# A change to a kernel

A Trainium2 kernel in raw Bass. Each change is traced through the code before it is run; then its result is given, and at the end why.

## The inputs

From the reference program:

~~~python
kernel_name = 'mk_adj_ffn_d1_adj_r2_e8e964'
~~~

The reference program's inputs, by name, type and shape:

~~~text
x: float32 [32, 256, 128]
adj: float32 [32, 256, 256]
nodemask: float32 [32, 256]
L0_gnn_W: float32 [128, 128]
L0_gnn_b: float32 [128]
L0_gnn_a1: float32 [128]
L0_gnn_a2: float32 [128]
L0_gnn_att_b: float32 []
L0_ffn_gate_w: float32 [128, 16]
L0_ffn_gate_b: float32 [16]
L0_ffn_w1: float32 [16, 128, 256]
L0_ffn_b1: float32 [16, 256]
L0_ffn_w2: float32 [16, 256, 128]
L0_ffn_b2: float32 [16, 128]
L0_ffn_gamma: float32 [128]
L0_ffn_beta: float32 [128]
~~~

## The kernel

This version passes the check below. Parts that the changes do not touch are left out, as marked.

~~~python
from contextlib import ExitStack
import concourse.bass as bass
from concourse import mybir
F32 = mybir.dt.float32
BF16 = mybir.dt.bfloat16
I32 = mybir.dt.int32
U32 = mybir.dt.uint32
ALU = mybir.AluOpType
ACT = mybir.ActivationFunctionType
AX = mybir.AxisListType.X
P = 128
D = 128
GRAPHS, NODES = 32, 256
TPG = NODES // P
PAIRS = GRAPHS // 2
RSQRT_BITS = 0x5F3759DF
GUESS_BITS = RSQRT_BITS - (1 << 30) - (1 << 22)
TPP = 2 * TPG
TILES = GRAPHS * TPG
TOKENS = GRAPHS * NODES
XCHUNKS = ((0, 4), (4, 8)) + tuple((lo, lo + 8) for lo in range(8, TILES, 8))
EARLY_X = 3
TPX = max(hi - lo for lo, hi in XCHUNKS)
EXPERTS, HID, TOPK = 16, 256, 2
assert EXPERTS == PAIRS
FC = HID // P
BT = 256
TPB = BT // P
ITEMS = TOKENS * TOPK
FULL = (ITEMS - EXPERTS * (BT - 1)) // BT + 1
TAILS = (ITEMS - FULL * BT) // P + EXPERTS - 1
UNITS = FULL + TAILS
AHEAD = FULL - TAILS
ORDER = tuple(range(AHEAD)) + tuple(b for i in range(TAILS) for b in (AHEAD + i, FULL + i))
IN_RING = 11
RING = 4
OUT_RING = 8
CAP = TOKENS + P
PAD_ROW = EXPERTS * CAP
RES, TO, WEIGHT = D, 2 * D, 2 * D + 1
RW = 2 * D + 2
HA = D + 2
W2_AT = TPG * HA
GT = 4
GROUPS = TILES // GT
CRING = 4
GOT_RING = 6
STORE_LAG = 3
CBANKS = 4
LOOP_FROM, LOOP_TO = 4, PAIRS - 2
SCATTERS = TPP * TOPK
EPS = 1e-5
def begun(turn, ago=1):
    return not isinstance(turn, int) or turn >= ago
def tiles_of(u):
    return TPB if ORDER[u] < FULL else 1
def sent(u, ring):
    return sum(tiles_of(v) for v in range(u % ring, u + 1, ring))
def valid(pair):
    return not isinstance(pair, int) or 0 <= pair < PAIRS
def build(nc, x, adj, nodemask, gnn_w, gnn_b, gnn_a1, gnn_a2, att_b, gate_w, gate_b, w1, w2, b1, b2, gamma, beta, out):
    ctx = ExitStack()
    with ctx:
        def sb(name, shape, dt=F32):
            return ctx.enter_context(nc.sbuf_tensor(name, shape, dt))
        def sem(name):
            return ctx.enter_context(nc.semaphore(name))
        sorted_x = nc.dram_tensor("sorted_x", (PAD_ROW + P, RW), F32, kind="Internal").ap()
        b2_even = nc.dram_tensor("b2_even", (EXPERTS, D), F32, kind="Internal").ap()
        token_y = nc.dram_tensor("token_y", (TOKENS * TOPK, D), F32, kind="Internal").ap()
        ident_aug = sb("ident_aug", [P, HA])
        ident = ident_aug[:, 0:P]
        before = sb("before", [P, P], BF16)
# ... lines 74 to 81 left out
        neg_half = sb("neg_half", [P, TPX])
        eps_t = sb("eps_t", [P, 1])
        w_raw = sb("w_raw", [D, D])
        w_less = sb("w_less", [D, D])
# ... lines 86 to 97 left out
        gate_aug = sb("gate_aug", [P, 2, EXPERTS])
        gamma_bc = sb("gamma_bc", [P, D])
        beta_bc = sb("beta_bc", [P, D])
        mask_t = sb("mask_t", [P, TILES])
# ... lines 102 to 128 left out
        chosen = sb("chosen", [P, TPP, EXPERTS], BF16)
        count = sb("count", [P, EXPERTS])
        row_of = sb("row_of", [P, TPP, EXPERTS])
        picked = sb("picked", [P, TPP, TOPK, EXPERTS])
        rows = sb("rows", [P, 2, TPP, TOPK], I32)
        cnt_i = sb("cnt_i", [P, 2, EXPERTS], I32)
        held = sb("held", [P, EXPERTS])
        nblk = sb("nblk", [P, 2, EXPERTS])
        last_blk = sb("last_blk", [P, 2, EXPERTS])
        taken = sb("taken", [P, EXPERTS])
        start_row = sb("start_row", [P, 2, EXPERTS])
        past = sb("past", [P, 2, EXPERTS])
        picks = sb("picks", [P, 2, 2, EXPERTS])
        blk = sb("blk", [P, 2, 6])
        entry = sb("entry", [P, 2, 2])
        tab = sb("tab", [1, 2 * P], I32)
        fill_row = sb("fill_row", [P, EXPERTS], I32)
        xb = sb("xb", [P, IN_RING, TPB, RW])
        w2_sb = sb("w2_sb", [P, EXPERTS, FC * D])
        w1_sb = sb("w1_sb", [P, IN_RING, HID])
        b1_sb = sb("b1_sb", [P, FC, EXPERTS])
        b2_bc = sb("b2_bc", [P, EXPERTS, D])
        xbT = sb("xbT", [P, RING, BT])
        hid = sb("hid", [P, RING, FC, BT])
        yb = sb("yb", [P, OUT_RING, TPB, D])
        w2_raw = w1_sb[:, 0:2, :]
        centre = hid[:, 0, 0, 0:P]
        b2_raw = hid[:, 1, 0, 0:EXPERTS]
        b2_less = hid[0:EXPERTS, 2, 0, 0:D]
        got = sb("got", [P, GOT_RING, GT, TOPK, D])
        squares = sb("squares", [P, 2, GT, D])
        rs3 = sb("rs3", [P, CRING, 3, GT])
        z = sb("z", [P, CRING, GT, D])
        psum = ctx.enter_context(nc.psum_tensor("psum", [P, 8, 512], F32))
        xT_ps, adjT_ps, h_ps, s1_ps, agg_ps, route_ps = (
            psum[:, 0, :], psum[:, 1:3, :], psum[:, 3, :], psum[:, 4, :], psum[:, 5:7, :], psum[:, 7, :])
        agg_v = agg_ps[:, :, 0:TPG * (D + 1)].rearrange("p g (t c) -> p g t c", c=D + 1)
        h_v = h_ps[:, 0:TPG * HA].rearrange("p (t c) -> p t c", c=HA)
        gate_v = route_ps[:, 0:TPP * EXPERTS].rearrange("p (t e) -> p t e", e=EXPERTS)
        rank_v = route_ps[:, TPP * EXPERTS:2 * TPP * EXPERTS].rearrange("p (t e) -> p t e", e=EXPERTS)
        total_v = route_ps[:, 2 * TPP * EXPERTS:(2 * TPP + 1) * EXPERTS]
        weights_in, consts_in, late_in = sem("weights_in"), sem("consts_in"), sem("late_in")
        w2_in = [sem(f"w2_in{p}") for p in range(2)]
        b2_ready, b2_kept = sem("b2_ready"), sem("b2_kept")
        const_done, gate_ready = sem("const_done"), sem("gate_ready")
        pool_step, dve_step = sem("pool_step"), sem("dve_step")
        setup_pe, setup_dve = sem("setup_pe"), sem("setup_dve")
        x_in = [sem(f"x_in{c}") for c in range(len(XCHUNKS))]
        adj_in_s = [sem(f"adj_in{p}") for p in range(2)]
        stats1, rstd1_done, xn_done = sem("stats1"), sem("rstd1_done"), sem("xn_done")
        xT_done, xT_copied = sem("xT_done"), sem("xT_copied")
        adjT_g, h_g, s1_done, h_sb_g, sig_g, att_g = (
            sem("adjT_g"), sem("h_g"), sem("s1_done"), sem("h_sb_g"), sem("sig_g"), sem("att_g"))
        agg_g, xmid_done = sem("agg_g"), sem("xmid_done")
        rstd2_done, xn2_done, xrow_done = sem("rstd2_done"), sem("xn2_done"), sem("xrow_done")
        x_kept = sem("x_kept")
        x2T_done, x2T_copied, gate_done = sem("x2T_done"), sem("x2T_copied"), sem("gate_done")
        chosen_done, rank_done, ranks_used, rows_done = (
            sem("chosen_done"), sem("rank_done"), sem("ranks_used"), sem("rows_done"))
        scattered = [sem(f"scattered{p}") for p in range(2)]
        fill_done, table_cols, table_ps, table_done, filled = (
            sem("fill_done"), sem("table_cols"), sem("table_ps"), sem("table_done"), sem("filled"))
        unit_in = [sem(f"unit_in{q}") for q in range(IN_RING)]
        w1_in = [sem(f"w1_in{q}") for q in range(IN_RING)]
        xbT_ps_done, xbT_done, l1_done, hid_done, l2_done, yb_done = (
            sem("xbT_ps_done"), sem("xbT_done"), sem("l1_done"), sem("hid_done"), sem("l2_done"), sem("yb_done"))
        yb_out = [sem(f"yb_out{q}") for q in range(OUT_RING)]
        b1_in, b2_in = sem("b1_in"), sem("b2_in")
        got_in = [sem(f"got_in{q}") for q in range(GOT_RING)]
        summed, squared, square_sums, std_done, z_done, res_done = (
            sem("summed"), sem("squared"), sem("square_sums"), sem("std_done"), sem("z_done"), sem("res_done"))
        res_out = [sem(f"res_out{q}") for q in range(CRING)]
        pool_passed, dve_passed, sp_passed = sem("pool_passed"), sem("dve_passed"), sem("sp_passed")
        def free_after(i, slot):
            return 16 * SCATTERS * ((i - slot) // 2)
        x_v = x.rearrange("g (p t) c -> p g (t c)", t=TPG)
        out_v = out.rearrange("g (p t) c -> p g (t c)", t=TPG)
        adj_v = adj.rearrange("g (p t) n -> g p (t n)", t=TPG)
        token_v = token_y.rearrange("(g p t k) c -> p g (t k c)", p=P, t=TPG, k=TOPK)
        block = ctx.enter_context(nc.Block())
        def load_x(engine, c):
            lo, hi = XCHUNKS[c]
            engine.dma_start(xmid[:, lo:hi, :].rearrange("p (g t) c -> p g (t c)", t=TPG), x_v[:, lo // TPG:hi // TPG, :]).then_inc(x_in[c], 16)
        def load_w1(engine, u):
            e = engine.value_load(tab[0:1, P + ORDER[u]:P + ORDER[u] + 1], min_val=0, max_val=EXPERTS - 1)
            engine.dma_start(w1_sb[:, u % IN_RING, :], w1[bass.ds(e, 1), :, :].rearrange("a p c -> p (a c)")
                             ).then_inc(w1_in[u % IN_RING], 16)
        @block.sync
        def _(sp):
            for dst, src in ((w_raw[:, :], gnn_w), (vec[:, 0:1], gnn_a1.rearrange("(p a) -> p a", a=1)),
                             (vec[:, 1:2], gnn_a2.rearrange("(p a) -> p a", a=1)),
                             (vec[:, 2:3], gnn_b.rearrange("(p a) -> p a", a=1)),
                             (h_bias[:, 0:D], gnn_b.rearrange("(a c) -> a c", a=1)),
                             (att_b_sb[:, :], att_b.rearrange("(a c) -> a c", a=1)), (b2_raw, b2)):
                sp.dma_start(dst, src).then_inc(weights_in, 16)
            sp.dma_start(mask_rows[:, :], nodemask).then_inc(consts_in, 16)
            def load_adj(i):
                for p in range(2):
                    if begun(i):
                        sp.wait_ge(adjT_g, 2 * i + p - 1)
                    sp.dma_start(adj_in[:, p, :, :].rearrange("p t n -> p (t n)"), adj_v[2 * i + p, :, :]).then_inc(adj_in_s[p], 16)
            def load_w2(e, slot):
                if begun(e, 2):
                    sp.wait_ge(h_g, 2 * e - 2)
                sp.dma_start(w2_raw[:, slot, :], w2[bass.ds(e, 1), :, :].rearrange("a p c -> p (a c)")
                             ).then_inc(w2_in[slot], 16)
            load_adj(0)
            for dst, src in ((gate_w_sb[:, :], gate_w), (gate_last[:, :], gate_w[D - 1, :].partition_broadcast(P)),
                             (gate_b_bc[:, :], gate_b.partition_broadcast(P)),
                             (gamma_bc[:, :], gamma.partition_broadcast(P)),
                             (beta_bc[:, :], beta.partition_broadcast(P))):
                sp.dma_start(dst, src).then_inc(late_in, 16)
# ... lines 241 to 262 left out
            def load_unit(u):
                q, n = u % IN_RING, tiles_of(u)
                row = sp.value_load(tab[0:1, ORDER[u]:ORDER[u] + 1], min_val=0, max_val=PAD_ROW + P - n * P)
                if u >= IN_RING:
                    v = u - IN_RING
                    sp.wait_ge(yb_out[v % OUT_RING], 16 * sent(v, OUT_RING))
                    sp.sem_inc(sp_passed, 1)
                sp.dma_start(xb[:, q, 0:n, :], sorted_x[bass.ds(row, n * P), :].rearrange("(p t) c -> p t c", t=n)
                             ).then_inc(unit_in[q], 16)
# ... lines 272 to 276 left out
            sp.sem_inc(sp_passed, 1)
            for u in range(UNITS):
                load_unit(u)
            for u in range(UNITS - OUT_RING, UNITS):
                sp.wait_ge(yb_out[u % OUT_RING], 16 * sent(u, OUT_RING))
            sp.sem_inc(sp_passed, 1)
            def load_group(g):
                q = g % GOT_RING
                if g >= GOT_RING:
                    sp.wait_ge(summed, g - GOT_RING + 1)
                sp.dma_start(got[:, q, :, :, :].rearrange("p (g t) k c -> p g (t k c)", t=TPG),
                             token_v[:, g * GT // TPG:(g + 1) * GT // TPG, :]).then_inc(got_in[q], 16)
            for g in range(GROUPS):
                load_group(g)
            for q in range(CRING):
                sp.wait_ge(res_out[q], 16 * GROUPS // CRING)
        @block.gpsimd
        def _(pool):
# ... lines 295 to 300 left out
            g.memset(neg_half[:, :], -0.5).then_inc(const_done, 1)
            g.memset(eps_t[:, :], EPS).then_inc(const_done, 1)
            g.memset(xnT[:, :], 1.0).then_inc(const_done, 1)
            g.memset(xn2T[:, :], 1.0).then_inc(const_done, 1)
# ... lines 305 to 311 left out
            for dst, pattern, base, by_partition in (
# ... lines 313 to 316 left out
                g.iota(dst, pattern=pattern, base=base, channel_multiplier=by_partition,
                       allow_small_or_imprecise_dtypes=True).then_inc(const_done, 1)
            def rstd1_of(c):
                lo, hi = XCHUNKS[c]
                pool.wait_ge(stats1, c + 1)
                g.tensor_scalar(rs1[:, lo:hi], mv1[:, lo:hi, 1], EPS, None, ALU.add).then_inc(pool_step, 1)
                g.tensor_scalar(shift1[:, 0, lo:hi], mv1[:, lo:hi, 0], -1.0, None, ALU.mult).then_inc(pool_step, 1)
                pool.wait_ge(pool_step, 3 + 3 * c + 2)
                g.tensor_tensor(rstd1[:, lo:hi], rs1[:, lo:hi], neg_half[:, 0:hi - lo], ALU.pow).then_inc(pool_step, 1)
                pool.wait_ge(pool_step, 3 + 3 * c + 3)
                g.tensor_tensor(shift1[:, 1, lo:hi], shift1[:, 0, lo:hi], rstd1[:, lo:hi], ALU.mult
                                ).then_inc(rstd1_done, (hi - lo) // TPP)
            def scatter(slot):
                for t in range(TPP):
                    for k in range(TOPK):
                        pool.indirect_dma_start(
                            sorted_x, bass.IndirectOffsetOnAxis(ap=rows[:, slot, t, k:k + 1], axis=0),
                            xrow[:, slot, k, t, :], None).then_inc(scattered[slot], 16)
            def turn(i, slot):
                pool.wait_ge(xrow_done, i + 1)
                pool.wait_ge(rows_done, i + 1)
                pool.sem_inc(pool_passed, 1)
                scatter(slot)
# ... lines 340 to 344 left out
            def send(u):
                q, h = u % IN_RING, u % OUT_RING
                pool.wait_ge(yb_done, u + 1)
                pool.sem_inc(pool_passed, 1)
                for t in range(tiles_of(u)):
                    pool.indirect_dma_start(
                        token_y, bass.IndirectOffsetOnAxis(ap=xb[:, q, t, TO:TO + 1].bitcast(I32), axis=0),
                        yb[:, h, t, :], None, bounds_check=ITEMS - 1, oob_is_err=False).then_inc(yb_out[h], 16)
            for u in range(UNITS):
                send(u)
            def finish(i):
                pool.wait_ge(z_done, i + 1)
                tiles = z[:, i % CRING, :, :]
                g.tensor_tensor(tiles, tiles, xmid[:, i * GT:(i + 1) * GT, :], ALU.add).then_inc(res_done, 1)
            for i in range(GROUPS):
                finish(i)
        @block.scalar
        def _(act):
            for c in range(EARLY_X):
                load_x(act, c)
            def norm1(i):
                act.wait_ge(rstd1_done, i + 1)
                if begun(i):
                    act.wait_ge(xT_done, i)
                for t in range(TPP):
                    tile = bass.ds(i * TPP + t, 1)
                    last = act.activation(xn[:, t, :], xmid[:, tile, :].rearrange("p a c -> p (a c)"), ACT.Identity,
                                          bias=shift1[:, 1, tile], scale=rstd1[:, tile])
                last.then_inc(xn_done, 1)
            def transposed2(i):
                act.wait_ge(x2T_done, i + 1)
                if begun(i):
                    act.wait_ge(gate_done, i)
                act.copy(xn2T[0:D - 1, :], xT_ps[0:D - 1, :]).then_inc(x2T_copied, 1)
            def keep(i, slot):
                if begun(i, 2):
                    act.wait_ge(scattered[slot], free_after(i, slot))
                act.copy(xrow[:, slot, :, :, TO].bitcast(I32), result_row[:, :, bass.ds(i * TPP, TPP)])
                act.copy(xrow[:, slot, 1, :, 0:D], xn2[:, :, :])
                act.copy(xrow[:, slot, 0, :, 0:2 * D].rearrange("p t (a c) -> p t a c", c=D),
                         xn2[:, :, None, :].broadcast_to([P, TPP, 2, D])).then_inc(x_kept, 1)
            def weigh(i, slot):
                act.wait_ge(chosen_done, i + 1)
                for k in range(TOPK):
                    last = act.activation(xrow[:, slot, k, :, WEIGHT], lead[:, :], ACT.Sigmoid, scale=1.0 - 2.0 * k)
                last.then_inc(xrow_done, 1)
            def transposed(i):
                act.wait_ge(xT_done, i + 1)
                if begun(i):
                    act.wait_ge(h_g, 2 * i)
                act.copy(xnT[0:D - 1, :], xT_ps[0:D - 1, :]).then_inc(xT_copied, 1)
            def keep_h(i, p, slot):
                act.wait_ge(h_g, 2 * i + p + 1)
                if begun(i, 2):
                    act.wait_ge(agg_g, 2 * i + p - 3)
                act.copy(h_sb[:, slot, p, :, :], h_v)
                act.copy(w2_sb[:, bass.ds(i, 1), p * D:(p + 1) * D].rearrange("p a c -> p (a c)"), h_ps[:, W2_AT:W2_AT + D]
                         ).then_inc(h_sb_g, 1)
            def sigmoids(i, slot):
                act.wait_ge(s1_done, i + 1)
                for p in range(2):
                    act.wait_ge(h_sb_g, 2 * i + p + 1)
                    if begun(i):
                        act.wait_ge(att_g, 2 * i + p - 1)
                    for t in range(TPG):
                        last = act.activation(sig[:, p, t, :], s1_ps[:, p * NODES:(p + 1) * NODES], ACT.Sigmoid,
                                              bias=h_sb[:, slot, p, t, HA - 1:HA])
                    last.then_inc(sig_g, 1)
            def norm2(i):
                act.wait_ge(rstd2_done, i + 1)
                if begun(i):
                    act.wait_ge(x2T_done, i)
                    act.wait_ge(x_kept, i)
                for t in range(TPP):
                    last = act.activation(xn2[:, t, :], xmid[:, bass.ds(i * TPP + t, 1), :].rearrange("p a c -> p (a c)"),
                                          ACT.Identity, bias=rs2[:, 1, t:t + 1], scale=rs2[:, 0, t:t + 1])
                last.then_inc(xn2_done, 1)
            def turn(m, slot):
# ... lines 423 to 439 left out
            act.wait_ge(const_done, 16)
            act.activation(warm[:, :], eps_t[:, :], ACT.Sigmoid)
            norm1(0)
            transposed(0)
            for m in range(-1, LOOP_FROM):
                turn(m, m % 2)
            with act.Fori(0, (LOOP_TO - LOOP_FROM) // 2) as j:
                for s in range(2):
                    turn(LOOP_FROM + 2 * j + s, (LOOP_FROM + s) % 2)
            for m in range(LOOP_TO, PAIRS + 2):
                turn(m, m % 2)
            act.wait_ge(fill_done, 1)
            for e in range(1, EXPERTS, 2):
                row = act.value_load(fill_row[0:1, e:e + 1], min_val=0, max_val=PAD_ROW - P)
                act.dma_start(sorted_x[bass.ds(row, P), :], pad_rows[:, :]).then_inc(filled, 16)
            def relu(u):
                n = tiles_of(u) * P
                e = bass.ds(act.value_load(tab[0:1, P + ORDER[u]:P + ORDER[u] + 1], min_val=0, max_val=EXPERTS - 1), 1)
                act.wait_ge(l1_done, u + 1)
                if u >= RING:
                    act.wait_ge(l2_done, u - RING + 1)
                for c in range(FC):
                    last = act.activation(hid[:, u % RING, c, 0:n], psum[:, 2 + u % 2, c * BT:c * BT + n], ACT.Relu,
                                          bias=b1_sb[:, c, e])
                last.then_inc(hid_done, 1)
            act.wait_ge(table_done, 1)
            act.wait_ge(b1_in, 16)
            for u in range(UNITS):
                relu(u)
                if u + IN_RING < UNITS:
                    load_w1(act, u + IN_RING)
            def square(g):
                act.wait_ge(summed, g + 1)
                if g >= 2:
                    act.wait_ge(square_sums, g - 1)
                act.activation(squares[:, g % 2, :, :].rearrange("p t c -> p (t c)"), psum[:, g % CBANKS, :], ACT.Square
                               ).then_inc(squared, 1)
            def deviation(g):
                q = g % CRING
                act.wait_ge(square_sums, g + 1)
                act.activation(rs3[:, q, 1, :], rs3[:, q, 0, :], ACT.Sqrt, bias=eps_t[:, :], scale=1.0 / D).then_inc(std_done, 1)
            def store_group(g):
                q = g % CRING
                act.wait_ge(res_done, g + 1)
                act.dma_start(out_v[:, g * GT // TPG:(g + 1) * GT // TPG, :],
                              z[:, q, :, :].rearrange("p (g t) c -> p g (t c)", t=TPG)).then_inc(res_out[q], 16)
            act.activation(warm[:, :], eps_t[:, :], ACT.Sqrt)
            for g in range(GROUPS + 1):
                if g < GROUPS:
                    square(g)
                if g:
                    deviation(g - 1)
                if g >= STORE_LAG:
                    store_group(g - STORE_LAG)
            for g in range(GROUPS + 1 - STORE_LAG, GROUPS):
                store_group(g)
        @block.vector
        def _(dve):
            v = nc.vector
            steps = [0]
            def step(instruction):
                instruction.then_inc(dve_step, 1)
                steps[0] = steps[0] + 1
                return steps[0]
            def setup_weights():
                dve.wait_ge(weights_in, 16 * 7)
                v.tensor_copy(a1_bc[:, :], vec[:, 0:1].broadcast_to([P, P])).then_inc(setup_dve, 1)
                v.tensor_tensor(vec[:, 3:4], vec[:, 0:1], vec[:, 1:2], ALU.add).then_inc(setup_dve, 1)
                v.tensor_scalar(w_less[:, :], w_raw[:, :], w_raw[:, D - 1:D], None, ALU.subtract).then_inc(setup_dve, 1)
                v.memset(h_bias[:, D:D + 1], 1.0).then_inc(setup_dve, 1)
                v.memset(e_last[:, 0:P - 1], 0.0).then_inc(setup_dve, 1)
                v.memset(e_last[:, P - 1:P], 1.0).then_inc(setup_dve, 1)
                dve.wait_ge(const_done, 16)
                v.tensor_copy(ident_aug[:, D + 1:D + 2], vec[:, 1:2]).then_inc(setup_dve, 1)
                v.tensor_scalar(centre, ident[:, :], -1.0 / D, None, ALU.add).then_inc(setup_dve, 1)
                step(v.tensor_copy(count[:, :], first_row[:, :]))
            def setup_projection():
                dve.wait_ge(setup_pe, 1)
                v.tensor_tensor(h_bias[:, D + 1:D + 2], psum[0:1, 3, 0:1], att_b_sb[:, :], ALU.add
                                ).then_inc(setup_dve, 1)
                dve.wait_ge(setup_pe, 2)
                n = step(v.tensor_copy(mask_t[:, :].rearrange("p (g t) -> p t g", t=TPG),
                                       psum[:, 1, 0:TILES].rearrange("p (t g) -> p t g", t=TPG)))
                v.tensor_copy(u1_bc[:, :], psum[:, 2, 0:P]).then_inc(setup_dve, 1)
                dve.wait_ge(setup_pe, 3)
                v.tensor_copy(w_aug[:, :], psum[:, 0, 0:HA]).then_inc(setup_dve, 1)
                dve.wait_ge(dve_step, n)
                step(v.tensor_tensor(mask_sq[:, :], mask_t[:, :], mask_t[:, :], ALU.mult))
                dve.wait_ge(setup_pe, 4)
                v.tensor_copy(b2_less, psum[0:EXPERTS, 7, 0:D]).then_inc(b2_ready, 1)
            def setup_gate():
                dve.wait_ge(late_in, 16 * 5)
                n = step(v.tensor_tensor(gate_aug[:, 0, :], gate_w_sb[:, :], gate_last[:, :], ALU.subtract))
                dve.wait_ge(dve_step, n)
                v.scalar_tensor_tensor(out=gate_aug[:, 1, :], in0=gate_b_bc[:, :], scalar=ident[:, D - 1:D],
                                       in1=gate_aug[:, 0, :], op0=ALU.mult, op1=ALU.add).then_inc(gate_ready, 1)
            def stats_of(c):
                lo, hi = XCHUNKS[c]
                dve.wait_ge(x_in[c], 16)
                if c:
                    dve.wait_ge(stats1, c)
                for t in range(lo, hi):
                    n = step(v.bn_stats(st1[:, t - lo, :], xmid[:, t, :]))
                dve.wait_ge(dve_step, n)
                for t in range(lo, hi):
                    last = v.bn_aggr(mv1[:, t, :], st1[:, t - lo, :])
                last.then_inc(stats1, 1)
            def attend(i, p, t):
                if t == 0:
                    dve.wait_ge(adjT_g, 2 * i + p + 1)
                    dve.wait_ge(sig_g, 2 * i + p + 1)
                last = v.scalar_tensor_tensor(
                    out=att[:, p, t, :], in0=adjT_ps[:, p, t * NODES:(t + 1) * NODES],
                    scalar=mask_t[:, bass.ds((2 * i + p) * TPG + t, 1)], in1=sig[:, p, t, :], op0=ALU.mult, op1=ALU.mult)
                if t == TPG - 1:
                    last.then_inc(att_g, 1)
            def by_graph(cols, i):
                return cols[:, bass.ds(i * TPP, TPP)].rearrange("p (g t) -> p g t", t=TPG)
            def row_numbers(i):
                dve.wait_ge(rank_done, i + 1)
                return step(v.tensor_tensor(row_of[:, :, :], rank_v, count[:, None, :].broadcast_to([P, TPP, EXPERTS]),
                                            ALU.add))
            def pick(n):
                dve.wait_ge(dve_step, n)
                v.tensor_tensor(count[:, :], count[:, :], total_v, ALU.add).then_inc(ranks_used, 1)
                return step(v.tensor_tensor(picked[:, :, :, :], onehot[:, :, :, :],
                                            row_of[:, :, None, :].broadcast_to([P, TPP, TOPK, EXPERTS]), ALU.mult))
            def place(i, slot, n):
                if begun(i, 2):
                    dve.wait_ge(scattered[slot], free_after(i, slot))
                dve.wait_ge(dve_step, n)
                with nc.allow_low_precision(reason="whole numbers below 2**24 are summed in float32, then stored as int32"):
                    v.tensor_reduce(rows[:, slot, :, :], picked[:, :, :, :], axis=AX, op=ALU.add).then_inc(rows_done, 1)
            def residual_and_place(m, slot):
                i, res, put, now = m - 1, valid(m - 1), valid(m - 3), valid(m)
# ... lines 575 to 624 left out
            def half_bits(n):
                dve.wait_ge(dve_step, n)
                return step(v.tensor_scalar(bits[:, 0, :], var_eps[:, :].bitcast(I32), 1, None, ALU.arith_shift_right))
            def first_guess(n):
                dve.wait_ge(dve_step, n)
                return step(v.tensor_scalar(bits[:, 1, :], bits[:, 0, :], -1.0, float(GUESS_BITS), ALU.mult, ALU.add))
            guesses = [bits[:, 1, :].bitcast(F32), newton[:, 2, :], newton[:, 3, :], rs2[:, 0, :]]
            def square(k, n):
                dve.wait_ge(dve_step, n)
                return step(v.tensor_tensor(newton[:, 0, :], guesses[k], guesses[k], ALU.mult))
            def times_variance(n):
                dve.wait_ge(dve_step, n)
                return step(v.tensor_tensor(newton[:, 1, :], newton[:, 0, :], var_eps[:, :], ALU.mult))
            def better_guess(k, n):
                dve.wait_ge(dve_step, n)
                return step(v.scalar_tensor_tensor(out=guesses[k + 1], in0=newton[:, 1, :], scalar=1.5, in1=guesses[k],
                                                   op0=ALU.add, op1=ALU.mult))
            def shift2(n):
                dve.wait_ge(dve_step, n)
                v.scalar_tensor_tensor(out=rs2[:, 1, :], in0=mv2[:, :, 0], scalar=-1.0, in1=rs2[:, 0, :],
                                       op0=ALU.mult, op1=ALU.mult).then_inc(rstd2_done, 1)
            def largest(i):
                dve.wait_ge(gate_done, i + 1)
                dve.sem_inc(dve_passed, 1)
                for t in range(TPP):
                    n = step(v.max(m8[:, t, :], gate_v[:, t, :]))
                return n
            def which(i, n):
                dve.wait_ge(dve_step, n)
                dve.sem_inc(dve_passed, 1)
                for t in range(TPP):
                    n = step(v.max_index(i8[:, t, :], m8[:, t, :], gate_v[:, t, :]))
                if begun(i):
                    dve.wait_ge(xrow_done, i)
                v.tensor_tensor(lead[:, :], m8[:, :, 0], m8[:, :, 1], ALU.subtract)
                return n
            def one_hot(n):
                dve.wait_ge(dve_step, n)
                return step(v.tensor_tensor(
                    onehot[:, :, :, :],
                    i8[:, :, 0:TOPK].rearrange("p t (k a) -> p t k a", a=1).broadcast_to([P, TPP, TOPK, EXPERTS]),
                    iota_e[:, None, None, :].broadcast_to([P, TPP, TOPK, EXPERTS]), ALU.is_equal))
            def choose(n):
                dve.wait_ge(dve_step, n)
                v.tensor_tensor(chosen[:, :, :], onehot[:, :, 0, :], onehot[:, :, 1, :], ALU.add).then_inc(chosen_done, 1)
# ... lines 670 to 697 left out
            def turn(m, slot):
                residual_and_place(m, 1 - slot)
                norm_and_route(m, variance_and_attention(m))
# ... lines 701 to 743 left out
            dve.wait_ge(dve_step, n)
            n = step(v.tensor_scalar(taken[:, :], picks[:, 1, 0, :], 0.0, float(BT), ALU.max, ALU.mult))
            dve.wait_ge(dve_step, n)
            step(v.tensor_copy(start_row[:, 0, :], first_row[:, :]))
# ... lines 748 to 755 left out
            dve.wait_ge(dve_step, n)
            n = step(v.tensor_tensor_scan(last_blk[:, 1, :], ones_f[:, 0:EXPERTS], nblk[:, 1, :], 0.0, ALU.mult, ALU.add))
            dve.wait_ge(dve_step, n)
            n = step(v.tensor_tensor(past[:, :, :], last_blk[:, :, :],
                                     unit_of[:, :, None].broadcast_to([P, 2, EXPERTS]), ALU.is_le))
            dve.wait_ge(dve_step, n)
            step(v.tensor_reduce(blk[:, :, 0], past[:, :, :], axis=AX, op=ALU.add))
            n = step(v.tensor_tensor(picks[:, :, 0, :], past[:, :, :], nblk[:, :, :], ALU.mult))
            dve.wait_ge(dve_step, n)
            n = step(v.tensor_reduce(blk[:, :, 1], picks[:, :, 0, :], axis=AX, op=ALU.add))
            n = step(v.tensor_tensor(picks[:, :, 1, :], iota_e[:, None, :].broadcast_to([P, 2, EXPERTS]),
                                     blk[:, :, 0:1].broadcast_to([P, 2, EXPERTS]), ALU.is_equal))
            dve.wait_ge(dve_step, n)
            n = step(v.tensor_tensor(picks[:, :, 0, :], picks[:, :, 1, :], start_row[:, :, :], ALU.mult))
            dve.wait_ge(dve_step, n)
            step(v.tensor_reduce(blk[:, :, 2], picks[:, :, 0, :], axis=AX, op=ALU.add))
            step(v.tensor_tensor(blk[:, :, 3], unit_of[:, :], blk[:, :, 1], ALU.subtract))
            step(v.tensor_scalar(blk[:, :, 4], blk[:, :, 0], float(EXPERTS), None, ALU.is_lt))
            n = step(v.tensor_scalar(entry[:, :, 1], blk[:, :, 0], float(EXPERTS - 1), None, ALU.min))
            dve.wait_ge(dve_step, n)
            n = step(v.tensor_tensor(blk[:, :, 5], blk[:, :, 3], blk[:, :, 4], ALU.mult))
            dve.wait_ge(dve_step, n)
            n = step(v.scalar_tensor_tensor(out=blk[:, 0, 3:4], in0=blk[:, 0, 5:6], scalar=float(BT), in1=blk[:, 0, 2:3],
                                            op0=ALU.mult, op1=ALU.add))
            n = step(v.scalar_tensor_tensor(out=blk[:, 1, 3:4], in0=blk[:, 1, 5:6], scalar=float(P), in1=blk[:, 1, 2:3],
                                            op0=ALU.mult, op1=ALU.add))
            dve.wait_ge(dve_step, n)
            n = step(v.tensor_scalar(blk[:, :, 1], blk[:, :, 4], -float(PAD_ROW), float(PAD_ROW), ALU.mult, ALU.add))
            dve.wait_ge(dve_step, n)
            step(v.tensor_tensor(entry[:, :, 0], blk[:, :, 3], blk[:, :, 1], ALU.add))
# ... lines 786 to 789 left out
            v.scalar_tensor_tensor(out=blk[:, 1, 0:2], in0=blk[:, 0, 1:3], scalar=blk[:, 0, 0:1], in1=entry[:, 0, :],
                                   op0=ALU.mult, op1=ALU.add).then_inc(table_cols, 1)
            dve.wait_ge(table_ps, 1)
            v.tensor_copy(tab[:, :], psum[0:1, 0, 0:2 * P]).then_inc(table_done, 1)
            def unit_x(u):
                n = tiles_of(u) * P
                dve.wait_ge(xbT_ps_done, u + 1)
                if u >= RING:
                    dve.wait_ge(l1_done, u - RING + 1)
                v.tensor_copy(xbT[:, u % RING, 0:n], psum[:, u % 2, 0:n]).then_inc(xbT_done, 1)
            def unit_y(u):
                q, h, n = u % IN_RING, u % OUT_RING, tiles_of(u)
                e = bass.ds(dve.value_load(tab[0:1, P + ORDER[u]:P + ORDER[u] + 1], min_val=0, max_val=EXPERTS - 1), 1)
                if u >= OUT_RING:
                    dve.wait_ge(yb_out[h], 16 * sent(u - OUT_RING, OUT_RING))
                dve.wait_ge(l2_done, u + 1)
                s = step(v.tensor_tensor(
                    yb[:, h, 0:n, :], psum[:, 4 + u % 2, 0:n * D].rearrange("p (t c) -> p t c", c=D),
                    b2_bc[:, e, :].broadcast_to([P, n, D]), ALU.add))
                dve.wait_ge(dve_step, s)
                for t in range(n):
                    last = v.scalar_tensor_tensor(out=yb[:, h, t, :], in0=yb[:, h, t, :],
                                                  scalar=xb[:, q, t, WEIGHT:WEIGHT + 1],
                                                  in1=xb[:, q, t, RES:RES + D], op0=ALU.mult, op1=ALU.add)
                last.then_inc(yb_done, 1)
            def add_beta(k):
                tiles = xmid[:, bass.ds(k * GT, GT), :]
                v.tensor_tensor(tiles, tiles, beta_bc[:, None, :].broadcast_to([P, GT, D]), ALU.add)
            dve.wait_ge(table_done, 1)
            dve.wait_ge(b2_in, 16)
            for u in range(UNITS + 2):
                if u < UNITS:
                    unit_x(u)
                if u >= 2:
                    unit_y(u - 2)
                if u % 3 == 2 and u // 3 < GROUPS:
                    add_beta(u // 3)
            def add_squares(g):
                dve.wait_ge(squared, g + 1)
                if g >= CRING:
                    dve.wait_ge(std_done, g - CRING + 1)
                v.tensor_reduce(rs3[:, g % CRING, 0, :], squares[:, g % 2, :, :], axis=AX, op=ALU.add).then_inc(square_sums, 1)
            def scale(g):
                q = g % CRING
                dve.wait_ge(std_done, g + 1)
                n = step(v.reciprocal(rs3[:, q, 2, :], rs3[:, q, 1, :]))
                dve.wait_ge(dve_step, n)
                if g >= CRING:
                    dve.wait_ge(res_out[q], 16 * (g // CRING))
                for t in range(GT):
                    last = v.scalar_tensor_tensor(out=z[:, q, t, :], in0=psum[:, g % CBANKS, t * D:(t + 1) * D],
                                                  scalar=rs3[:, q, 2, t:t + 1], in1=gamma_bc[:, :], op0=ALU.mult, op1=ALU.mult)
                last.then_inc(z_done, 1)
            for g in range(GROUPS + 1):
                if g < GROUPS:
                    add_squares(g)
                if g:
                    scale(g - 1)
        @block.tensor
        def _(pe):
            mm, tr = nc.tensor.matmul, nc.tensor.transpose
            pe.wait_ge(const_done, 16)
            pe.wait_ge(setup_dve, 8)
            mm(psum[0:1, 3, 0:1], vec[:, 2:3], vec[:, 3:4], start=True, stop=True).then_inc(setup_pe, 1)
            mm(psum[:, 2, 0:P], w_less[:, :], a1_bc[:, :], start=True, stop=True)
            pe.wait_ge(consts_in, 16)
            for t in range(TPG):
                last = tr(psum[:, 1, t * GRAPHS:(t + 1) * GRAPHS], mask_rows[:, :].rearrange("g (p t) -> g p t", t=TPG)[:, :, t],
                          ident[0:GRAPHS, 0:GRAPHS])
            last.then_inc(setup_pe, 1)
            mm(psum[:, 0, 0:HA], w_less[:, :], ident_aug[:, :], start=True, stop=False)
            pe.wait_ge(setup_dve, 9)
            mm(psum[:, 0, 0:HA], e_last[:, :], h_bias[:, :], start=False, stop=True).then_inc(setup_pe, 1)
            mm(psum[0:EXPERTS, 7, 0:D], b2_raw, centre, start=True, stop=True).then_inc(setup_pe, 1)
            pe.wait_ge(setup_dve, 11)
            def transpose_x(i):
                pe.wait_ge(xn_done, i + 1)
                if begun(i, 4):
                    pe.wait_ge(x2T_copied, i - 3)
                for t in range(TPP):
                    last = tr(xT_ps[:, t * P:(t + 1) * P], xn[:, t, :], ident[:, :])
                last.then_inc(xT_done, 1)
            def transpose_adj(i):
                for p in range(2):
                    pe.wait_ge(adj_in_s[p], 16 * (i + 1))
                    if begun(i):
                        pe.wait_ge(att_g, 2 * i + p - 1)
                    for jt in range(TPG):
                        for it in range(TPG):
                            last = tr(adjT_ps[:, p, jt * NODES + it * P:jt * NODES + (it + 1) * P],
                                      adj_in[:, p, it, :].rearrange("p (j u) -> p j u", u=TPG)[:, :, jt], ident[:, :])
                    last.then_inc(adjT_g, 1)
            def project(i, p, slot):
                if p == 0:
                    pe.wait_ge(xT_copied, i + 1)
                if begun(i) or p:
                    pe.wait_ge(h_sb_g, 2 * i + p)
                for t in range(TPG):
                    c = (p * TPG + t) * P
                    mm(h_v[:, t, :], xnT[:, c:c + P], w_aug[:, :], start=True, stop=True)
                if p == 0:
                    pe.wait_ge(w2_in[slot], 16 * ((i - slot) // 2 + 1))
                mm(h_ps[:, W2_AT:W2_AT + D], w2_raw[:, slot, p * P:(p + 1) * P], centre, start=True, stop=True).then_inc(h_g, 1)
            def project_s1(i):
                if begun(i):
                    pe.wait_ge(sig_g, 2 * i)
                mm(s1_ps, u1_bc[:, :], xnT[:, :], start=True, stop=True).then_inc(s1_done, 1)
            def aggregate(i, slot):
                if begun(i):
                    pe.wait_ge(xmid_done, i)
                for p in range(2):
                    pe.wait_ge(h_sb_g, 2 * i + p + 1)
                    pe.wait_ge(att_g, 2 * i + p + 1)
                    for it in range(TPG):
                        for jt in range(TPG):
                            last = mm(agg_v[:, p, it, :], att[:, p, jt, it * P:(it + 1) * P], h_sb[:, slot, p, jt, 0:D + 1],
                                      start=(jt == 0), stop=(jt == TPG - 1))
                    last.then_inc(agg_g, 1)
            def transpose_x2(i, fronts):
                pe.wait_ge(xn2_done, i + 1)
                pe.wait_ge(xT_copied, fronts)
                for t in range(TPP):
                    last = tr(xT_ps[:, t * P:(t + 1) * P], xn2[:, t, :], ident[:, :])
                last.then_inc(x2T_done, 1)
            def gate(i):
                if not begun(i):
                    pe.wait_ge(gate_ready, 1)
                pe.wait_ge(x2T_copied, i + 1)
                if begun(i):
                    pe.wait_ge(ranks_used, i)
                for t in range(TPP):
                    last = mm(gate_v[:, t, :], xn2T[:, t * P:(t + 1) * P], gate_aug[:, 1, :], start=True, stop=True)
                last.then_inc(gate_done, 1)
            def rank(i):
                pe.wait_ge(chosen_done, i + 1)
                for t in range(TPP):
                    for s in range(t):
                        mm(rank_v[:, t, :], ones[:, :], chosen[:, s, :], start=(s == 0), stop=False)
                    mm(rank_v[:, t, :], before[:, :], chosen[:, t, :], start=(t == 0), stop=True)
                for t in range(TPP):
                    last = mm(total_v, ones[:, :], chosen[:, t, :], start=(t == 0), stop=(t == TPP - 1))
                last.then_inc(rank_done, 1)
            def turn(m, slot):
# ... lines 933 to 958 left out
            pe.wait_ge(table_cols, 1)
            mm(psum[0:1, 0, 0:P], blk[:, 1, 0:1], ident[:, :], start=True, stop=True)
            mm(psum[0:1, 0, P:2 * P], blk[:, 1, 1:2], ident[:, :], start=True, stop=True).then_inc(table_ps, 1)
            pe.wait_ge(table_done, 1)
            def turn_x(u):
                q = u % IN_RING
                pe.wait_ge(unit_in[q], 16 * (u // IN_RING + 1))
                if u >= 2:
                    pe.wait_ge(xbT_done, u - 1)
                for t in range(tiles_of(u)):
                    last = tr(psum[:, u % 2, t * P:(t + 1) * P], xb[:, q, t, 0:D], ident[:, :])
                last.then_inc(xbT_ps_done, 1)
            def layer1(u):
                n = tiles_of(u) * P
                pe.wait_ge(xbT_done, u + 1)
                pe.wait_ge(w1_in[u % IN_RING], 16 * (u // IN_RING + 1))
                if u >= 2:
                    pe.wait_ge(hid_done, u - 1)
                for c in range(FC):
                    last = mm(psum[:, 2 + u % 2, c * BT:c * BT + n],
                              w1_sb[:, u % IN_RING, c * P:(c + 1) * P], xbT[:, u % RING, 0:n],
                              start=True, stop=True)
                last.then_inc(l1_done, 1)
            def layer2(u, e):
                pe.wait_ge(hid_done, u + 1)
                if u >= 2:
                    pe.wait_ge(yb_done, u - 1)
                for t in range(tiles_of(u)):
                    for c in range(FC):
                        last = mm(psum[:, 4 + u % 2, t * D:(t + 1) * D], hid[:, u % RING, c, t * P:(t + 1) * P],
                                  w2_sb[:, e, c * D:(c + 1) * D].rearrange("p a c -> p (a c)"),
                                  start=(c == 0), stop=(c == FC - 1))
                last.then_inc(l2_done, 1)
            def expert_of(u):
                return bass.ds(pe.value_load(tab[0:1, P + ORDER[u]:P + ORDER[u] + 1], min_val=0, max_val=EXPERTS - 1), 1)
            pe.wait_ge(h_sb_g, 2 * PAIRS)
            e1 = e2 = None
            for u in range(UNITS + 2):
                e0 = expert_of(u) if u < UNITS else None
                if u < UNITS:
                    turn_x(u)
                if 1 <= u <= UNITS:
                    layer1(u - 1)
                if u >= 2:
                    layer2(u - 2, e2)
                e1, e2 = e0, e1
            def add_pair(g):
                q, bank = g % GOT_RING, g % CBANKS
                pe.wait_ge(got_in[q], 16 * (g // GOT_RING + 1))
                if g >= CBANKS:
                    pe.wait_ge(z_done, g - CBANKS + 1)
                y_v = psum[:, bank, :].rearrange("p (t c) -> p t c", c=D)
                mm(y_v, ident[:, :], got[:, q, :, 0, :], start=True, stop=False)
                mm(y_v, ident[:, :], got[:, q, :, 1, :], start=False, stop=True).then_inc(summed, 1)
            for g in range(GROUPS):
                add_pair(g)
def kernel(x, adj, nodemask, L0_gnn_W, L0_gnn_b, L0_gnn_a1, L0_gnn_a2, L0_gnn_att_b, L0_ffn_gate_w, L0_ffn_gate_b,
           L0_ffn_w1, L0_ffn_b1, L0_ffn_w2, L0_ffn_b2, L0_ffn_gamma, L0_ffn_beta):
    import numpy as np
    import concourse.bacc as bacc
    from concourse.bass_utils import run_bass_kernel_spmd
    w1, w2 = np.asarray(L0_ffn_w1), np.asarray(L0_ffn_w2)
    w2 = w2.transpose(0, 2, 1)
    b1 = np.asarray(L0_ffn_b1).reshape(EXPERTS, FC, P).transpose(2, 1, 0)
    arrays = dict(
        x=x, adj=adj, nodemask=nodemask, gnn_w=L0_gnn_W, gnn_b=L0_gnn_b, gnn_a1=L0_gnn_a1, gnn_a2=L0_gnn_a2,
        att_b=np.asarray(L0_gnn_att_b).reshape(1), gate_w=L0_ffn_gate_w, gate_b=L0_ffn_gate_b, w1=w1, w2=w2,
        b1=b1, b2=np.asarray(L0_ffn_b2).T,
        gamma=L0_ffn_gamma, beta=L0_ffn_beta)
    arrays = {f"{name}_dram": np.ascontiguousarray(a) for name, a in arrays.items()}
    nc = bacc.Bacc("TRN2", target_bir_lowering=False, num_devices=1)
    args = [nc.dram_tensor(name, a.shape, F32, kind="ExternalInput").ap() for name, a in arrays.items()]
    out = nc.dram_tensor("out_dram", (GRAPHS, NODES, D), F32, kind="ExternalOutput").ap()
    build(nc, *args, out)
    return run_bass_kernel_spmd(nc, [arrays], core_ids=[0]).results[0]["out_dram"]
~~~

## The check

Each version is built for the chip and then run in the instruction-level simulator with its race detector on. The run must end, and the outputs must be finite and agree with the reference within bounds. A version can fail by a data race, a semaphore race, a deadlock, NaN or inf, wrong values, a read of memory that it has not written, or a refusal by the build. The simulator fills memory that was never written with NaN and refuses most reads of bytes that still belong to an earlier tile. The race detector takes semaphore waits and drains, with what follows from them, as order. Queue order serves between TensorE's matmuls and transposes, except in the row-tile case below; on another engine it does not order a compute instruction's write after an earlier compute instruction's read, whatever the distance. It also counts as data races, when nothing orders them, two engines on one PSUM bank and 32-partition quadrant, reads included; two matmuls from different row tiles of one tiling mode into one bank and quadrant; and two Pool instructions in which different Q7 cores both read or both write the same 16 partitions, the cores being counted from each operand's start partition. A wait on an engine's compute instruction covers its earlier compute instructions. Most reads of SBUF or PSUM bytes last written under another tensor's name are refused, padding included.

## Change 1, to the kernel above

~~~diff
--- before.py
+++ after.py
@@ -156,8 +156,8 @@
         b2_raw = hid[:, 1, 0, 0:EXPERTS]
         b2_less = hid[0:EXPERTS, 2, 0, 0:D]
         got = sb("got", [P, GOT_RING, GT, TOPK, D])
-        squares = sb("squares", [P, 2, GT, D])
-        rs3 = sb("rs3", [P, CRING, 3, GT])
+        squares = sb("squares", [P, 2, D])
+        rs3 = sb("rs3", [P, CRING, 2, GT])
         z = sb("z", [P, CRING, GT, D])
         psum = ctx.enter_context(nc.psum_tensor("psum", [P, 8, 512], F32))
         xT_ps, adjT_ps, h_ps, s1_ps, agg_ps, route_ps = (
@@ -167,6 +167,8 @@
         gate_v = route_ps[:, 0:TPP * EXPERTS].rearrange("p (t e) -> p t e", e=EXPERTS)
         rank_v = route_ps[:, TPP * EXPERTS:2 * TPP * EXPERTS].rearrange("p (t e) -> p t e", e=EXPERTS)
         total_v = route_ps[:, 2 * TPP * EXPERTS:(2 * TPP + 1) * EXPERTS]
+        sums_v = psum[:, CBANKS, 0:CRING * GT].rearrange("p (q t) -> p q t", t=GT)
+        hold_ps = psum[:, CBANKS + 1, :]
         weights_in, consts_in, late_in = sem("weights_in"), sem("consts_in"), sem("late_in")
         w2_in = [sem(f"w2_in{p}") for p in range(2)]
         b2_ready, b2_kept = sem("b2_ready"), sem("b2_kept")
@@ -195,8 +197,8 @@
         yb_out = [sem(f"yb_out{q}") for q in range(OUT_RING)]
         b1_in, b2_in = sem("b1_in"), sem("b2_in")
         got_in = [sem(f"got_in{q}") for q in range(GOT_RING)]
-        summed, squared, square_sums, std_done, z_done, res_done = (
-            sem("summed"), sem("squared"), sem("square_sums"), sem("std_done"), sem("z_done"), sem("res_done"))
+        summed, square_sums, std_done, z_done, res_done = (
+            sem("summed"), sem("square_sums"), sem("std_done"), sem("z_done"), sem("res_done"))
         res_out = [sem(f"res_out{q}") for q in range(CRING)]
         pool_passed, dve_passed, sp_passed = sem("pool_passed"), sem("dve_passed"), sem("sp_passed")
         def free_after(i, slot):
@@ -470,14 +472,18 @@
                     load_w1(act, u + IN_RING)
             def square(g):
                 act.wait_ge(summed, g + 1)
-                if g >= 2:
-                    act.wait_ge(square_sums, g - 1)
-                act.activation(squares[:, g % 2, :, :].rearrange("p t c -> p (t c)"), psum[:, g % CBANKS, :], ACT.Square
-                               ).then_inc(squared, 1)
+                for t in range(GT):
+                    n = g * GT + t
+                    if n >= 2:
+                        act.wait_ge(square_sums, n - 1)
+                    act.activation(squares[:, t % 2, :], psum[:, g % CBANKS, t * D:(t + 1) * D], ACT.Square,
+                                   accum_out=sums_v[:, g % CRING, t:t + 1]).then_inc(square_sums, 1)
             def deviation(g):
                 q = g % CRING
-                act.wait_ge(square_sums, g + 1)
-                act.activation(rs3[:, q, 1, :], rs3[:, q, 0, :], ACT.Sqrt, bias=eps_t[:, :], scale=1.0 / D).then_inc(std_done, 1)
+                act.wait_ge(square_sums, (g + 1) * GT)
+                if g >= CRING:
+                    act.wait_ge(z_done, g - CRING + 1)
+                act.activation(rs3[:, q, 0, :], sums_v[:, q, :], ACT.Sqrt, bias=eps_t[:, :], scale=1.0 / D).then_inc(std_done, 1)
             def store_group(g):
                 q = g % CRING
                 act.wait_ge(res_done, g + 1)
@@ -824,27 +830,19 @@
                     unit_y(u - 2)
                 if u % 3 == 2 and u // 3 < GROUPS:
                     add_beta(u // 3)
-            def add_squares(g):
-                dve.wait_ge(squared, g + 1)
-                if g >= CRING:
-                    dve.wait_ge(std_done, g - CRING + 1)
-                v.tensor_reduce(rs3[:, g % CRING, 0, :], squares[:, g % 2, :, :], axis=AX, op=ALU.add).then_inc(square_sums, 1)
             def scale(g):
                 q = g % CRING
                 dve.wait_ge(std_done, g + 1)
-                n = step(v.reciprocal(rs3[:, q, 2, :], rs3[:, q, 1, :]))
+                n = step(v.reciprocal(rs3[:, q, 1, :], rs3[:, q, 0, :]))
                 dve.wait_ge(dve_step, n)
                 if g >= CRING:
                     dve.wait_ge(res_out[q], 16 * (g // CRING))
                 for t in range(GT):
                     last = v.scalar_tensor_tensor(out=z[:, q, t, :], in0=psum[:, g % CBANKS, t * D:(t + 1) * D],
-                                                  scalar=rs3[:, q, 2, t:t + 1], in1=gamma_bc[:, :], op0=ALU.mult, op1=ALU.mult)
+                                                  scalar=rs3[:, q, 1, t:t + 1], in1=gamma_bc[:, :], op0=ALU.mult, op1=ALU.mult)
                 last.then_inc(z_done, 1)
-            for g in range(GROUPS + 1):
-                if g < GROUPS:
-                    add_squares(g)
-                if g:
-                    scale(g - 1)
+            for g in range(GROUPS):
+                scale(g)
         @block.tensor
         def _(pe):
             mm, tr = nc.tensor.matmul, nc.tensor.transpose
@@ -1010,6 +1008,13 @@
                 y_v = psum[:, bank, :].rearrange("p (t c) -> p t c", c=D)
                 mm(y_v, ident[:, :], got[:, q, :, 0, :], start=True, stop=False)
                 mm(y_v, ident[:, :], got[:, q, :, 1, :], start=False, stop=True).then_inc(summed, 1)
+            def hold_clock(n):
+                for _ in range(n):
+                    mm(hold_ps, ident[:, :], w2_sb[:, 0:2, :].rearrange("p e c -> p (e c)"), start=True, stop=True)
+            for u in range(UNITS - OUT_RING, UNITS):
+                pe.wait_ge(yb_out[u % OUT_RING], 16 * sent(u, OUT_RING))
+                hold_clock(tiles_of(u))
+            hold_clock(2)
             for g in range(GROUPS):
                 add_pair(g)
 def kernel(x, adj, nodemask, L0_gnn_W, L0_gnn_b, L0_gnn_a1, L0_gnn_a2, L0_gnn_att_b, L0_ffn_gate_w, L0_ffn_gate_b,
~~~

### Trace

1. Hunks in order.
 - `squares` shrinks to `[P, 2, D]`; `rs3` shrinks to `[P, CRING, 2, GT]`.
 - New views: `sums_v` (PSUM bank 4, 16 columns) and `hold_ps` (the whole of bank 5).
 - Semaphore `squared` goes; `square_sums` stays, now incremented by ScalarE.
 - `square` becomes four activations per group with `accum_out` in `sums_v`; `deviation` reads `sums_v` and gains a wait on `z_done`.
 - VectorE: `add_squares` goes; `scale` uses `rs3` rows 0 and 1; the loop runs `scale(0..GROUPS-1)`.
 - TensorE: `hold_clock` matmuls into bank 5, behind waits on `yb_out`, ahead of `add_pair`.

2. Constants. ITEMS = 16384. FULL = (16384 - 4080) // 256 + 1 = 49. TAILS = 3840 // 128 + 15 = 45. UNITS = 94, AHEAD = 4, TILES = 64, GROUPS = 16. The last OUT_RING units are 86 to 93. Unit u ≥ 4 is full when u is even and a tail when odd, so unit 86 has 2 tiles and unit 93 has 1.

3. Shapes. `sums_v` is 4*4 = 16 fp32 columns of bank 4. `squares[:, t % 2, :]` is [P, 128], matching `psum[:, g % CBANKS, t * D:(t + 1) * D]`. `accum_out` is [P, 1] fp32; a 4-byte ScalarE write to PSUM is allowed by the Trainium skill's page "PSUM — Partial Sum Buffer". `hold_ps` is 512 fp32, one bank, and the moving operand `w2_sb[:, 0:2, :]` is 2*256 = 512 columns. These agree.

4. Is `squares` overwritten while an earlier activation still writes it? Tile n uses slot n % 2, last written by n - 2. `act.wait_ge(square_sums, n - 1)` means tiles 0 to n - 2 have completed. At n = 2 it waits for 1, at n = 32 for 31, at n = 63 for 62. Increments already issued suffice for every value, so there is neither a hang nor an open write.

5. Does `deviation` read finished sums? `deviation(g)` waits for `(g + 1) * GT`: 4 for g = 0, 64 for g = 15, all issued by `square(g)` one or more calls before. Its `z_done` wait at g = 4 asks for 1, which is `scale(0)`; that needs only `std_done` 1. No cycle appears: `square(5)`, issued before `deviation(4)`, needs `summed` 6, hence `add_pair(5)` with `z_done` ≥ 2, which follows from `std_done` 2, already given by `deviation(1)`.

6. Can `square(g + 4)` overwrite `sums_v[:, q]` before `deviation(g)` has read it? `square(4)` waits for `summed` 5; `add_pair(4)` waits for `z_done` 1; `scale(0)` waits for `std_done` 1, which is the completion of `deviation(0)`. The chain orders the write after the read.

7. `rs3` reuse. `deviation(4)` writes row 0 of slot 0 after `z_done` 1, so `scale(0)` has finished both the reciprocal's read of row 0 and the scalar reads of row 1. The reciprocal of `scale(4)` writes row 1 after `std_done` 5, which carries the same order. `squared` has no remaining wait among the printed lines.

8. Banks 0 to 3 in the tail. `square(g)` on ScalarE and `scale(g)` on VectorE both read bank g % 4. `scale(g)` waits for `std_done`, and that activation waited for all four squares of the group, so the two reads do not overlap. `square(g + 1)` may run beside `scale(g)`, in a different bank.

9. `hold_clock` and bank 5. Who used bank 5 last? `layer2(u, e)` writes `psum[:, 4 + u % 2, ...]`, so odd units use bank 5, and the last is unit 93. VectorE reads it in `unit_y(93)`: `psum[:, 4 + u % 2, 0:n * D]` after `dve.wait_ge(l2_done, u + 1)`, i.e. 94. That read signals its end through `yb_done` reaching 94.

10. TensorE issue order at the end: `layer2(92)`, `layer2(93)`, then the new loop. `layer2(93)` waits for `yb_done` ≥ 92, which covers units 0 to 91. So when the loop starts, `unit_y(92)` (bank 4) and `unit_y(93)` (bank 5) may both be unfinished.

11. First trip, u = 86: `pe.wait_ge(yb_out[6], 16 * sent(86, 8))`. Slot 6 receives from units 6, 14, ..., 86. Those increments come from `send(86)`, which waits for `yb_done` ≥ 87. Does that say anything of unit 93? It covers VectorE only through `unit_y(86)`; unit 94, which would share the slot, does not exist. Then `hold_clock(2)` writes all of `hold_ps` with two matmuls.

12. Nothing else on TensorE stands between `layer2(93)` and these matmuls. Bank 5 holds the unit 93 product that VectorE has yet to read, and the hold matmuls with `start=True` overwrite its columns 0 to 127. `unit_y(93)`'s read and this write are unordered: `l2_done` orders the read after `layer2(93)` only, and no wait orders the hold after `yb_done` 94.

13. Later trips. u = 92 waits for slot 4, which implies `yb_done` ≥ 93, still short of unit 93. Only u = 93 waits for slot 5 with `sent(93, 8)`, which needs `send(93)` and so `yb_done` 94. Seven trips of the loop therefore write bank 5 without that order. The same PSUM page says two engines on one bank and 32-partition quadrant at once collide, reads included, with nothing arbitrating.

14. Bank 4 under `sums_v`: `square(0)` waits for `summed` 1, and `add_pair(0)` follows the u = 93 wait, so `unit_y(92)` has finished by then. This place is sound, as are `w2_sb` reads, covered by `pe.wait_ge(h_sb_g, 2 * PAIRS)`.

15. Weighing. The left-out lines precede this phase and cannot supply a wait between `layer2(93)` and the hold matmuls. The accumulator ring, the semaphore counts and the shapes hold. The bank 5 overlap is unordered on every schedule; finite wrong values for unit 93's rows would be its consequence, behind the race. The forecast is a data race between the first `hold_clock` matmuls and `unit_y(93)`.

Verdict before the run: it fails with a data race (chance of passing: 4 in 100).

### Result

The version failed with a data race.

~~~text
PsumBankConflict: PSUM bank conflict (core 0): DVE READ(psum) and the earlier PE WRITE(psum) both use PSUM bank 5, partitions 0-31, and nothing orders them: the earlier instruction is PE instruction #1416 and engine DVE is only synchronized with PE instructions through #1410.
Prior Instruction I-14438 :  PE Matmult wait:S[yb_out1]>=208 out=[dt.float32@psum_set+2560:[[4096, 128], [1, 512]]] in=[dt.float32@w2_sb_set:[[4096, 128], [1, 512]], dt.float32@ident_aug_set:[[130, 128], [1, 128]]] start_tensor_calc=True stop_tensor_calc=True tile_size=(128, 128) tile_position=(0, 0) 
Current Instruction I-10424 : DVE TensorTensor out=[dt.float32@yb_set+1280:[[2048, 128], [1, 128]]] in=[dt.float32@psum_set+2560:[[4096, 128], [1, 128]], dt.float32@b2_bc_set:R[DVE_tmp_10429][[2048, 128], [1, 128]]] op=AluOpType.add  update:S[dve_step]++1
~~~

## Trying a fix

Steps 9 to 13 found it. Wait 208 on `yb_out1` is unit 89's, 13 tiles times 16; its hold is PE #1416, after five for units 86 to 88. `psum_set+2560` is bank 5, `yb_set+1280` slot 5: `unit_y(93)`. #1410 is `layer2(93)`. A bank idle since the experts began suffices.

~~~diff
--- before.py
+++ after.py
@@ -169,5 +169,5 @@
         total_v = route_ps[:, 2 * TPP * EXPERTS:(2 * TPP + 1) * EXPERTS]
         sums_v = psum[:, CBANKS, 0:CRING * GT].rearrange("p (q t) -> p q t", t=GT)
-        hold_ps = psum[:, CBANKS + 1, :]
+        hold_ps = psum[:, CBANKS + 2, :]
         weights_in, consts_in, late_in = sem("weights_in"), sem("consts_in"), sem("late_in")
         w2_in = [sem(f"w2_in{p}") for p in range(2)]
~~~

Bank 6 is used by no printed line of the expert or tail phase. Its earlier readers are covered before the holds: `layer2(93)` waited for `hid_done` 94 and `yb_done` 92, which cover earlier ScalarE and VectorE work, left-out setup included. Bank 4 under `sums_v` follows the wait for unit 93. No wait or count changes. The remaining risk is a second fault in the new `accum_out` path, which steps 4 to 8 argue is ordered. Chance of passing: 90 in 100.

The patched version passed the check.

The pass confirms that bank 5 was the fault, and it bears out the new `accum_out` path in the simulator; the patched version was not run on a chip. The patch cures the fault: it adds no wait, keeps the hold matmuls beside `unit_y(93)` and gives up no part of the change. That bank 6 is free rests partly on left-out lines, but they come before the waits of `layer2(93)`.

## Why change 1 failed

Two engines on one PSUM bank and 32-partition quadrant need an order, reads included; the rule comes from the check and the Trainium skill's PSUM page. Before the change TensorE wrote nothing to bank 5 after `layer2(93)`, since `add_pair` uses banks 0 to 3. On a chip the hold matmul could overwrite the unit's product before VectorE reads it, or collide, so a chip is harmed too; this was not run.

The trace in hindsight. Steps 10 to 13 decided it and hold. Step 15 names "the first `hold_clock` matmuls", whereas the message prints a later one; the same missing order covers both. The counts hold on recounting: 49, 45, 94, and seven unordered trips. The failing run settled bank 5 only. The pass of the patched version supports the findings of steps 4 to 8 and 14 on `squares`, `sums_v` and `rs3`, whose lines it leaves as they were. Step 15 dismissed the left-out lines because they precede this phase, which the printed order bears out. No second fault showed.

To carry over. When filler matmuls are added between two phases, take the bank and quadrants they write and check that, for each of them, the waits ahead of it together cover every earlier access there by another engine, reads and the accesses of the final units included.
